# A change to a kernel

A Trainium2 kernel in raw Bass for eight cores. Each change is traced through the code before it is run; then its result is given, and at the end why.

## The kernel

This version passes the check below. Parts that the changes do not touch are left out, as marked.

~~~python
from contextlib import ExitStack
import concourse.bass as bass
import concourse.mybir as mybir
ALU = mybir.AluOpType
ACT = mybir.ActivationFunctionType
AX = mybir.AxisListType
F32 = mybir.dt.float32
F16 = mybir.dt.float16
I32 = mybir.dt.int32
I16 = mybir.dt.int16
P = 128
EPS = 1e-5
INTER = 1376
CORES = 8
def mamba_ffn(nc, ctx_t, x_gate, x_own, win_t, conv_w, conv_b, xproj_t, dt_t, dt_b, a_log, d_skip, lut_rep, shape_c,
              idx_gu, idx_dn, out):
    DM, L = ctx_t.shape
    DI = win_t.shape[1]
    DS = a_log.shape[1]
    DR = dt_t.shape[0]
    KC = conv_w.shape[1]
    NX = xproj_t.shape[1]
    TO, HID = x_own.shape
    ET, KM, TT, ST = DI // P, DM // P, TO // P, HID // P
    OWN = L - TO
    NLUT = 16
    NPAIR = NLUT // 2
    HALF = P // 2
    KG = HID // HALF
    JT = -(-INTER // P)
    NH = 2 * JT
    JD = 5
    NS = NH + JD
    TREE = JT - JD
    GRP = 2
    NGRP = DS // GRP
    DEC_RING = 3
    FAR, EVEN = 2, 6
    HSLOTS = 4
    YSLOTS = 3
    RING = 4
    ACT_LINES = (5, 3, 1, 6, 2, 4, 0)
    LINES = len(ACT_LINES)
    PLANES = NLUT // 2
    def rows(j):
        return min(P, INTER - j * P)
    def width(s):
        return KG * rows(s // 2) if s < NH else 2 * HID
    def gu_col(s):
        return sum(width(t) for t in range(s))
    def units(s):
        return [(c, min(512, width(s) - c)) for c in range(0, width(s), 512)]
    def unit_no(s):
        return sum(len(units(t)) for t in range(s))
    b_d = nc.dram_tensor("b_scratch", [DS, L], F32, kind="Internal").ap()
    ctx = ExitStack()
    with ctx:
        def sem(name):
            return ctx.enter_context(nc.semaphore(name))
        def sb(name, shape, dt=F32, stack=ctx):
            return stack.enter_context(nc.sbuf_tensor(name, shape, dt))
        bank = [ctx.enter_context(nc.psum_tensor(f"bank{i}", [P, 512], F32)) for i in range(8)]
        w_gu = sb("w_gu", [P, 2 * KG * INTER], F16)
        idx_d = sb("idx_d", [P, TREE, HID], I16)
        delta = sb("delta", [P, ET, L])
        du = sb("du", [P, ET, L])
        x1 = sb("x1", [P, TT, HID])
        gz = sb("gz", [P, TT, DI])
        acc_d = sb("acc_d", [P, TT, DI])
        z_t = sb("z_t", [P, TT, DI])
        ct = sb("ct", [P, TT, DS])
        neg_a = sb("neg_a", [P, ET, DS])
        cw = sb("cw", [P, ET, KC])
        vec = sb("vec", [P, 3, ET])
        halves = sb("halves", [P, 2 * ET])
# ... lines 76 to 87 left out
        sc = sb("sc", [P, 8])
        out_scale, tanh_scale = sc[:, 0:1], sc[:, 1:2]
        half = sb("half", [P, ST])
        stats = sb("stats", [P, ST, 6])
# ... lines 92 to 95 left out
        nsc = sb("nsc", [P, 3, TT])
        zn = x1[:].rearrange("p a (b t) -> p (a b) t", t=TO)
        z_tanh = z_t[:].rearrange("p a (b t) -> p (a b) t", t=TO)
        with ExitStack() as before:
            xpad = sb("xpad", [P, ET, L + KC - 1], stack=before)
            conv_diag = sb("conv_diag", [P, 2, KC, P], stack=before)
            warm = sb("warm", [P, 512], F16, stack=before)
            d_diag = sb("d_diag", [P, ET, P], stack=before)
            u_sb = sb("u_sb", [P, ET, L], stack=before)
            v_half = sb("v_half", [P, ET, L], stack=before)
            v_tanh = sb("v_tanh", [P, ET, L], stack=before)
            xg_sb = sb("xg_sb", [P, ST, HID], stack=before)
            xproj_sb = sb("xproj_sb", [P, ET, NX], stack=before)
            dt_sb = sb("dt_sb", [DR, DI], stack=before)
            xdbl = sb("xdbl", [NX, L], stack=before)
            sb("pad", [P, 564], stack=before)
            ctx_sb = sb("ctx_sb", [P, KM, L], stack=before)
            win_sb = sb("win_sb", [P, KM, DI], stack=before)
        with ExitStack() as scanning:
            sb("under_wd", [P, JD * HID], stack=scanning)
            y_part = sb("y_part", [P, YSLOTS, TT, DI], stack=scanning)
            assert TREE * HID == YSLOTS * TT * DI
            h = sb("h", [P, HSLOTS, ET, L], stack=scanning)
            b_rows = sb("b_rows", [P, 2, GRP, L], stack=scanning)
        wd = sb("wd", [P, JT, 2, HID], F16)
        wd_hi, wd_lo = wd[:, :, 0, :], wd[:, :, 1, :]
        pair = sb("pair", [P, 2, NPAIR, HID])
        bit0 = sb("bit0", [P, 2, HID], I16)
        bits = sb("bits", [P, 3, HID], I16)
        sb("rest", [P, HSLOTS * ET * L + 2 * GRP * L - 2 * NPAIR * HID - 5 * HID // 2])
        with ExitStack() as decoding:
            plane = sb("plane", [P, PLANES, 2 * KG * P], F16, stack=decoding)
            idx_in = sb("idx_in", [P, 2, KG * P], I32, stack=decoding)
            idx_s = sb("idx_s", [P, 2, 2 * KG * P], I16, stack=decoding)
        xn = sb("xn", [P, TT, KG, 2, HALF])
        xt_hi = sb("xt_hi", [P, KG, TO], F16)
        xt_lo = sb("xt_lo", [P, KG, TO], F16)
        g_tanh = sb("g_tanh", [P, RING, TO])
        q_gate = sb("q_gate", [P, RING, TO])
        h_hi = sb("h_hi", [P, JT, TO], F16)
        sb("under_planes", [P, PLANES * KG * P - TT * HID * 2 - KG * TO - 2 * RING * TO - JT * TO // 2])
        out_sb = sb("out_sb", [P, TT, HID])
        h_lo = sb("h_lo", [P, JT, TO], F16)
        names = """warm_ready cw_loaded cb_loaded vec_loaded consts_loaded lut_loaded xg_loaded proj_loaded
            x_loaded
            idxd_loaded half_ready halves_ready proj_half pad_zero setup_act diag_ready skip_diag lut_step table_ready xp_ready xpad_ready v_ready
            vh_ready u_ready xdbl_ready xdbl_copied dt_ready abs_ready relu_ready exp_ready w_ready t_ready ln_ready
            lnt_ready delta_ready du_ready ctt_ready ct_ready ud_ready ud_copied zstat zpow zn_ready ztanh_ready
            gz_ready gzt_ready gz_copied b_stored idx_cast planes_ready plane_free unit_ready unit_copied db_done dec_done scan_done
            ht_ready yp_ready y_even y_odd merged accd_done x1_ready fin_stat npow xn_ready xnt_ready xhi_ready
            xlo_ready
            bit0_ready masks_ready pairs_act line_seven picked level wdhi_ready wdlo_ready gu_ready tanh_ready q_ready
            hs_ready hhi_ready hlo_ready dn_ready out_ready out_stored""".split()
        S = {name: sem(name) for name in names}
        idx_loaded = [sem(f"idx_loaded{i}") for i in range(2)]
        in_loaded = [sem(f"in_loaded{k}") for k in range(KM)]
        conv_step = [sem(f"conv_step{i}") for i in range(2)]
        b_loaded = [sem(f"b_loaded{i}") for i in range(2)]
        block = ctx.enter_context(nc.Block())
        DEC_BANK = (0, 1, 2)
        CONV_BANK = (7, 3, 4, 5)
        CONV_PE = 2
        XP_ORDER = (2, 0, 3, 1)
        U_ORDER = (2, 3, 0, 1)
        V_COUNT = {2: 1, 3: 2, 0: 4, 1: 6}
        WARM = 9
        WARM_TURN = 8
        GU_BANK = (7, 0, 1, 2)
        OUT_BANK = (3, 4)
        TURN_BANK = (3, 4)
        DECAY_BANK = (5, 6, 7)
        IN_SCAN = 2
        TILES = (2,) * 10 + (1,) * 5 + (0,)
        SCAN_STEPS = [IN_SCAN + sum(TILES[:n]) for n in range(DS + 1)]
        assert SCAN_STEPS[DS] == NS and all(TILES[:DS - 1])
        def group(s):
            return sum(s >= SCAN_STEPS[n] for n in range(DS))
        def offset(s):
            g = group(s)
            return sum(width(t) for t in range(SCAN_STEPS[g - 1] if g else 0, s))
        def planes_through(g):
            return PLANES * (IN_SCAN + g)
        GATES = ((0,), (1, 2), (3, 4), (5,), (6, 7), (8, 9), (10,))
        assert len(GATES) == TREE + 1 and [j for g in GATES for j in g] == list(range(JT))
        def idx_count(s):
            return sum(16 if t < NH else 32 for t in range(s % 2, s + 1, 2))
        def decay_bank(n, et):
            return bank[DECAY_BANK[(n * ET + et) % DEC_RING]]
        @block.sync
        def _(sp):
            def load_idx(s):
                if s >= 2:
                    sp.wait_ge(S["idx_cast"], s - 1)
                if s < NH:
                    w = width(s)
                    sp.dma_start(idx_in[:, s % 2, 0:w], idx_gu[:, gu_col(s):gu_col(s) + w])\
                        .then_inc(idx_loaded[s % 2], 16)
                else:
                    j = s - NH
                    for side in range(2):
                        sp.dma_start(idx_in[side * HALF:(side + 1) * HALF, s % 2, :].rearrange("p (a h) -> p a h", a=2),
                                     idx_dn[:, j * HID:(j + 1) * HID].rearrange("(a p) h -> p a h", a=2))\
                            .then_inc(idx_loaded[s % 2], 16)
            for k in range(KM):
                sp.dma_start(ctx_sb[:, k, :], ctx_t[k * P:(k + 1) * P, :]).then_inc(in_loaded[k], 16)
                sp.dma_start(win_sb[:, k, :], win_t[k * P:(k + 1) * P, :]).then_inc(in_loaded[k], 16)
            sp.dma_start(xproj_sb[:], xproj_t.rearrange("(t p) k -> p t k", p=P)).then_inc(S["proj_loaded"], 16)
            sp.dma_start(dt_sb[:], dt_t).then_inc(S["proj_loaded"], 16)
            sp.wait_ge(in_loaded[KM - 1], 32)
            load_idx(0)
            sp.dma_start(xg_sb[:], x_gate.rearrange("(s p) h -> p s h", p=P)).then_inc(S["xg_loaded"], 16)
            load_idx(1)
            load_idx(2)
            sp.wait_ge(S["xdbl_copied"], 2)
            sp.dma_start(b_d, xdbl[DR:DR + DS, :]).then_inc(S["b_stored"], 16)
            sp.wait_ge(S["b_stored"], 16)
            sp.wait_ge(S["xp_ready"], ET)
            for g in range(NGRP):
                if g >= 2:
                    for s in range(SCAN_STEPS[(g - 2) * GRP], SCAN_STEPS[(g - 1) * GRP]):
                        if s + 2 < NS:
                            load_idx(s + 2)
                    sp.wait_ge(S["db_done"], (g - 1) * GRP)
                sp.dma_start(b_rows[:, g % 2], b_d[g * GRP:(g + 1) * GRP, :].partition_broadcast(P))\
                    .then_inc(b_loaded[g % 2], 16)
                if g == 1:
                    load_idx(3)
            for s in range(SCAN_STEPS[DS - 2 * GRP], NS - 2):
                load_idx(s + 2)
            sp.wait_ge(S["idx_cast"], NS)
            sp.dma_start(out_sb[:], x_own.rearrange("(c p) h -> p c h", p=P)).then_inc(S["x_loaded"], 16)
            sp.wait_ge(S["out_ready"], 2)
            sp.dma_start(out[0:P, :], out_sb[:, 0, :]).then_inc(S["out_stored"], 16)
            for c in range(2):
                cols = slice(c * (HID // 2), (c + 1) * (HID // 2))
                sp.wait_ge(S["out_ready"], 3 + c)
                sp.dma_start(out[P:TO, cols], out_sb[:, 1, cols]).then_inc(S["out_stored"], 16)
            sp.wait_ge(S["out_stored"], 3 * 16)
        @block.gpsimd
        def _(pool):
            pool.memset(half[:], -0.5).then_inc(S["half_ready"], 1)
            for et in range(ET):
                pool.memset(xpad[:, et, 0:KC - 1], 0.0).then_inc(S["pad_zero"], 1)
            pool.wait_ge(S["cb_loaded"], 16)
            pool.tensor_scalar(cb_half, vec[:, 0, :], 0.5, 1.0, ALU.mult, ALU.mult).then_inc(S["halves_ready"], 1)
            pool.wait_ge(S["proj_loaded"], 32)
            pool.tensor_scalar(xproj_sb[:], xproj_sb[:], 0.5, 1.0, ALU.mult, ALU.mult).then_inc(S["proj_half"], 1)
            pool.wait_ge(S["vec_loaded"], 48)
            pool.tensor_scalar(d_half, vec[:, 2, :], 0.5, 1.0, ALU.mult, ALU.mult).then_inc(S["halves_ready"], 1)
            pool.wait_ge(S["consts_loaded"], 16)
            pool.wait_ge(S["halves_ready"], 2)
            for et in range(ET):
                pool.tensor_scalar(d_diag[:, et, :], ident, d_half[:, et:et + 1], 1.0, ALU.mult, ALU.mult)\
                    .then_inc(S["skip_diag"], 1)
            pool.wait_ge(S["zstat"], ST + 3)
            pool.wait_ge(S["half_ready"], 1)
            pool.tensor_tensor(zsc[:, 2, :], zsc[:, 0, :], half[:], ALU.pow).then_inc(S["zpow"], 1)
            pool.wait_ge(S["zpow"], 1)
            pool.tensor_scalar(zsc[:, 3, :], zsc[:, 2, :], 0.5, 1.0, ALU.mult, ALU.mult).then_inc(S["zpow"], 1)
            pool.wait_ge(S["zpow"], 2)
            for st in range(ST):
                pool.tensor_scalar(zn[:, st, :], xg_sb[:, st, 0:TO], zsc[:, 1, st:st + 1], zsc[:, 3, st:st + 1],
                                   ALU.add, ALU.mult).then_inc(S["zn_ready"], 1)
            pool.dma_start(idx_d[:], idx_dn[:, JD * HID:].rearrange("p (j h) -> p j h", j=TREE)).then_inc(S["idxd_loaded"], 16)
            def state(n):
                g = n // GRP
                if n == 1:
                    pool.wait_ge(S["db_done"], 1)
                else:
                    pool.wait_ge(S["planes_ready"], planes_through(n - 1))
                if n % GRP == 0:
                    pool.wait_ge(b_loaded[g % 2], 16 * (g // 2 + 1))
                if n >= HSLOTS:
                    pool.wait_ge(S["ht_ready"], (n - HSLOTS + 1) * TT)
                pool.tensor_tensor(h[:, n % HSLOTS], du[:],
                                   b_rows[:, g % 2, n % GRP:n % GRP + 1, :].to_broadcast([P, ET, L]),
                                   ALU.mult).then_inc(S["db_done"], 1)
            def add(n):
                pool.wait_ge(S["yp_ready"], (n + 1) * TT)
                if n == 0:
                    pool.wait_ge(S["ud_copied"], TT)
                if n % 2 == 0:
                    if n >= 2:
                        pool.wait_ge(S["y_even"], 16 * (n // 2))
                    pool.dma_start(acc_d[:], y_part[:, n % YSLOTS], accum_op=ALU.add).then_inc(S["y_even"], 16)
                else:
                    if n >= 5:
                        pool.wait_ge(S["y_odd"], 16 * ((n - 3) // 2))
                    pool.dma_start(z_t[:], y_part[:, n % YSLOTS], accum_op=ALU.add).then_inc(S["y_odd"], 16)
            def merge():
                pool.wait_ge(S["yp_ready"], (DS - 1) * TT)
                pool.wait_ge(S["planes_ready"], planes_through(DS - 1))
                pool.wait_ge(S["y_odd"], 16 * (DS // 2 - 2))
                pool.tensor_tensor(z_t[:], z_t[:], y_part[:, (DS - 2) % YSLOTS], ALU.add).then_inc(S["merged"], 1)
                pool.wait_ge(S["merged"], 1)
                pool.wait_ge(S["y_even"], 16 * (DS // 2 - 1))
                pool.tensor_tensor(acc_d[:], acc_d[:], z_t[:], ALU.add).then_inc(S["merged"], 1)
            pool.wait_ge(S["zn_ready"], ST)
            for n in range(1, DS):
                if n == DS - 1:
                    add(n - 2)
                state(n)
                if 2 <= n < DS - 1 and n != 3:
                    add(n - 2)
            merge()
# ... lines 301 to 304 left out
            def low_down(j):
                pool.wait_ge(S["wdhi_ready"], j + 1)
                pool.tensor_tensor(wd_lo[:, JD + j, :], pair[:, j % 2, 0, :], wd_hi[:, JD + j, :], ALU.subtract)\
                    .then_inc(S["wdlo_ready"], 1)
# ... lines 309 to 311 left out
        def _(act):
# ... lines 313 to 316 left out
            with nc.allow_non_contiguous_dma(reason="512 numbers each"):
                act.dma_start(vec[:, 0, :], conv_b.rearrange("(t p) -> p t", p=P)).then_inc(S["cb_loaded"], 16)
                act.wait_ge(in_loaded[KM - 1], 32)
                act.dma_start(vec[:, 1, :], dt_b.rearrange("(t p) -> p t", p=P)).then_inc(S["vec_loaded"], 16)
                act.dma_start(vec[:, 2, :], d_skip.rearrange("(t p) -> p t", p=P)).then_inc(S["vec_loaded"], 16)
            act.dma_start(neg_a[:], a_log.rearrange("(t p) n -> p t n", p=P)).then_inc(S["vec_loaded"], 16)
            def copy_unit(s, i):
                c, w = units(s)[i]
                k = unit_no(s) + i
                act.wait_ge(S["unit_ready"], k + 1)
                if s < NH:
                    act.copy(w_gu[:, gu_col(s) + c:gu_col(s) + c + w], bank[DEC_BANK[k % 3]][:, 0:w])\
                        .then_inc(S["unit_copied"], 1)
                else:
                    r = slice(i * HALF, (i + 1) * HALF)
                    act.copy(wd_hi[r, s - NH, :], bank[DEC_BANK[k % 3]][0:HALF, :])
                    act.copy(wd_lo[r, s - NH, :], bank[DEC_BANK[k % 3]][HALF:P, :]).then_inc(S["unit_copied"], 1)
            def copy_units(s):
                for i in range(len(units(s))):
                    copy_unit(s, i)
            def cast(s):
                act.wait_ge(idx_loaded[s % 2], idx_count(s))
                w, g, c = width(s), group(s), offset(s)
                if g >= 2:
                    act.wait_ge(S["planes_ready"], planes_through(g - 2))
                act.activation(idx_s[:, g % 2, c:c + w], idx_in[:, s % 2, 0:w], ACT.Identity, bias=below)\
                    .then_inc(S["idx_cast"], 1)
            def decay(r):
                n, et = r // ET, r % ET
                if r >= DEC_RING:
                    act.wait_ge(S["scan_done"], r - DEC_RING + 1)
                if n == 0:
                    act.wait_ge(S["delta_ready"], et + 1)
                act.activation(decay_bank(n, et)[:], delta[:, et, :], ACT.Exp,
                               scale=neg_a[:, et, n:n + 1]).then_inc(S["dec_done"], 1)
            def weigh(n):
# ... lines 353 to 355 left out
                if n == 1:
                    act.wait_ge(S["gz_ready"], 1)
                    part = z_t
                else:
                    part = y_part[:, n % YSLOTS]
                if m >= 0 and m % 2 == 0:
                    act.wait_ge(S["y_even"], 16 * (m // 2 + 1))
                if m >= 3 and m % 2 == 1:
                    act.wait_ge(S["y_odd"], 16 * ((m - 1) // 2))
                for tt in range(TT):
                    act.wait_ge(S["ht_ready"], n * TT + tt + 1)
                    act.mul(part[:, tt, :], bank[TURN_BANK[tt]][:], ct[:, tt, n:n + 1]).then_inc(S["yp_ready"], 1)
            for i, et in enumerate(XP_ORDER):
                act.wait_ge(S["xp_ready"], i + 1)
                act.copy(xpad[:, et, KC - 1:], bank[3 + et][:]).then_inc(S["xpad_ready"], 1)
            act.wait_ge(S["consts_loaded"], 16)
            act.wait_ge(S["halves_ready"], 1)
            for i, et in enumerate(U_ORDER):
                if et < CONV_PE:
                    act.wait_ge(S["v_ready"], et + 1)
                    act.activation(delta[:, et, :], bank[CONV_BANK[et]][:], ACT.Identity, bias=vec[:, 0, et:et + 1])\
                        .then_inc(S["vh_ready"], 1)
                    act.activation(v_tanh[:, et, :], bank[CONV_BANK[et]][:], ACT.Tanh, scale=0.5,
                                   bias=cb_half[:, et:et + 1]).then_inc(S["vh_ready"], 1)
                else:
                    act.wait_ge(conv_step[et - CONV_PE], KC)
                    act.activation(v_tanh[:, et, :], delta[:, et, :], ACT.Tanh, scale=0.5).then_inc(S["vh_ready"], 1)
                if i == 0:
# ... lines 384 to 390 left out
            for et in range(ET):
                act.wait_ge(S["dt_ready"], et + 1)
                act.wait_ge(S["u_ready"], U_ORDER.index(et) + 1)
                act.activation(v_half[:, et, :], bank[CONV_BANK[et]][:], ACT.Abs, bias=vec[:, 1, et:et + 1])\
                    .then_inc(S["abs_ready"], 1)
                act.activation(delta[:, et, :], bank[CONV_BANK[et]][:], ACT.Relu, bias=vec[:, 1, et:et + 1])\
                    .then_inc(S["relu_ready"], 1)
                act.wait_ge(S["abs_ready"], et + 1)
# ... lines 399 to 416 left out
            for n in range(DS):
                for r in range(n * ET + DEC_RING, (n + 1) * ET):
                    decay(r)
                if n and TILES[n] == 1:
                    cast(SCAN_STEPS[n])
                if n:
                    own = range(SCAN_STEPS[n - 1], SCAN_STEPS[n])
                    for s in own:
                        for k in range(len(units(s))):
                            if (s, k) != (own[0], 0):
                                copy_unit(s, k)
                            if (s, k) == (own[0], 1) and TILES[n] == 2:
                                cast(SCAN_STEPS[n] + 1)
                if n == 0:
# ... lines 431 to 446 left out
            def line(j, k):
                if j >= 2 and k == 6:
                    act.wait_ge(S["picked"], 2 * (j - 1))
                if j >= 2 and k == 4:
                    act.wait_ge(S["level"], j - 1)
                if j >= 2 and k == 0:
                    act.wait_ge(S["wdlo_ready"], j - 1)
                act.activation(pair[:, j % 2, k, :], bit0[:, j % 2, :], ACT.Identity, scale=lut_d[:, k:k + 1],
                               bias=lut_all[:, 2 * k:2 * k + 1]).then_inc(S["pairs_act"], 1)
            def high_down(j):
                act.wait_ge(S["level"], j + 1)
                if j == 0:
                    act.wait_ge(S["scan_done"], DS * ET)
                    act.wait_ge(S["merged"], 2)
                act.copy(wd_hi[:, JD + j, :], pair[:, j % 2, 0, :]).then_inc(S["wdhi_ready"], 1)
            def gate(j):
                r = rows(j)
                act.wait_ge(S["gu_ready"], j + 1)
                if j >= RING:
                    act.wait_ge(S["q_ready"], j - RING + 1)
                act.activation(g_tanh[0:r, j % RING, :], bank[GU_BANK[j % 4]][0:r, 0:TO], ACT.Tanh,
                               scale=tanh_scale[0:r, :]).then_inc(S["tanh_ready"], 1)
            def high_h(j):
                r = rows(j)
                act.wait_ge(S["hs_ready"], j + 1)
                act.copy(h_hi[0:r, j, :], q_gate[0:r, j % RING, :]).then_inc(S["hhi_ready"], 1)
# ... lines 473 to 503 left out
        def _(dve):
            dve.memset(warm[:], 0.0).then_inc(S["warm_ready"], 1)
            dve.wait_ge(S["consts_loaded"], 16)
            dve.wait_ge(S["cw_loaded"], 16)
            dve.tensor_tensor(conv_diag[:].rearrange("p e k c -> p (e k) c"),
                              ident.unsqueeze(1).broadcast_to([P, CONV_PE * KC, P]),
                              cw[:, 0:CONV_PE, :].rearrange("p e k -> p (e k)").unsqueeze(2)
                              .broadcast_to([P, CONV_PE * KC, P]), ALU.mult).then_inc(S["diag_ready"], 1)
            step = S["lut_step"]
            dve.wait_ge(S["lut_loaded"], 16)
            dve.tensor_reduce(sc[:, 2:3], lut_in[:, NLUT // 2:], AX.X, ALU.max, apply_absolute_value=True)\
                .then_inc(step, 1)
            dve.wait_ge(step, 1)
# ... lines 517 to 529 left out
            dve.wait_ge(step, 7)
            dve.tensor_scalar(out_scale, sc[:, 4:5], lut_i[:, 0:1].bitcast(F32), 2.0 ** -5, ALU.mult, ALU.mult)\
                .then_inc(step, 1)
            twos = lut_all.rearrange("p (j two) -> p j two", two=2)
# ... lines 534 to 544 left out
            def planes(g, first, last, qs=range(PLANES)):
                w = sum(width(s) for s in range(first, last))
                c = offset(first)
                dve.wait_ge(S["idx_cast"], last)
                for q in qs:
                    if g and q + 1 < PLANES:
                        dve.wait_ge(S["plane_free"], (PLANES - 1) * (g - 1) + q + 1)
                    elif g:
                        dve.wait_ge(S["unit_ready"], unit_no(SCAN_STEPS[g - 1]))
                    dve.tensor_scalar(plane[:, q, c:c + w], idx_s[:, g % 2, c:c + w], float(q), None,
                                      ALU.is_equal).then_inc(S["planes_ready"], 1)
            def take(i):
                et = U_ORDER[i]
                dve.wait_ge(S["vh_ready"], V_COUNT[et])
                dve.scalar_tensor_tensor(u_sb[:, et, :], v_tanh[:, et, :], 1.0, delta[:, et, :],
                                         ALU.add, ALU.mult).then_inc(S["u_ready"], 1)
            dve.wait_ge(S["pad_zero"], ET)
            dve.wait_ge(S["cb_loaded"], 16)
            for et in range(CONV_PE, ET):
                dve.wait_ge(S["xpad_ready"], XP_ORDER.index(et) + 1)
                dve.tensor_scalar(delta[:, et, :], xpad[:, et, 0:L], cw[:, et, 0:1], vec[:, 0, et:et + 1],
                                  ALU.mult, ALU.add).then_inc(conv_step[et - CONV_PE], 1)
                for k in range(1, KC):
                    dve.wait_ge(conv_step[et - CONV_PE], k)
                    dve.scalar_tensor_tensor(delta[:, et, :], xpad[:, et, k:k + L], cw[:, et, k:k + 1],
                                             delta[:, et, :], ALU.mult, ALU.add).then_inc(conv_step[et - CONV_PE], 1)
            take(0)
            take(1)
# ... lines 573 to 587 left out
            def rounding(et):
                dve.wait_ge(S["w_ready"], et + 1)
                dve.scalar_tensor_tensor(v_tanh[:, et, :], v_tanh[:, et, :], 1.0, v_half[:, et, :],
                                         ALU.subtract, ALU.subtract).then_inc(S["t_ready"], 1)
            def finish_delta(et):
                dve.wait_ge(S["t_ready"], et + 1)
                dve.wait_ge(S["relu_ready"], et + 1)
                dve.tensor_tensor(delta[:, et, :], delta[:, et, :], v_tanh[:, et, :], ALU.subtract)\
                    .then_inc(S["lnt_ready"], 1)
                dve.wait_ge(S["ln_ready"], et + 1)
                dve.wait_ge(S["lnt_ready"], et + 1)
                dve.tensor_tensor(delta[:, et, :], delta[:, et, :], du[:, et, :], ALU.add)\
                    .then_inc(S["delta_ready"], 1)
            def delta_u(et):
                dve.wait_ge(S["delta_ready"], et + 1)
                dve.scalar_tensor_tensor(du[:, et, :], delta[:, et, :], 0.5, u_sb[:, et, :],
                                         ALU.mult, ALU.mult).then_inc(S["du_ready"], 1)
# ... lines 605 to 617 left out
            def scans(n):
                dve.wait_ge(S["db_done"], n + 1)
                for et in range(ET):
                    dve.wait_ge(S["dec_done"], n * ET + et + 1)
                    dve.tensor_tensor_scan(h[:, n % HSLOTS, et, :], decay_bank(n, et)[:],
                                           h[:, n % HSLOTS, et, :], 0.0, ALU.mult, ALU.add).then_inc(S["scan_done"], 1)
# ... lines 624 to 630 left out
            def lowest_bit(j):
                if j == 0:
                    dve.wait_ge(S["idxd_loaded"], 16)
                    dve.wait_ge(S["db_done"], DS)
                if j >= 2:
                    dve.wait_ge(S["pairs_act"], (j - 1) * LINES)
                    dve.wait_ge(S["line_seven"], j - 1)
                dve.tensor_scalar(bit0[:, j % 2, :], idx_d[:, j, :], 1, None, ALU.bitwise_and)\
                    .then_inc(S["bit0_ready"], 1)
            def line_seven(j):
                dve.wait_ge(S["bit0_ready"], j + 1)
                if j < 2:
                    dve.wait_ge(S["ht_ready"], (DS - 2 + 2 * j) * TT)
                else:
                    dve.wait_ge(S["picked"], 2 * (j - 2) + 1)
                dve.tensor_scalar(pair[:, j % 2, NPAIR - 1, :], bit0[:, j % 2, :], lut_d[:, NPAIR - 1:NPAIR],
                                  lut_all[:, NLUT - 2:NLUT - 1], ALU.mult, ALU.add).then_inc(S["line_seven"], 1)
            def mask(j, i):
                if j >= 1:
                    if i < 2:
                        dve.wait_ge(S["picked"], 2 * (j - 1) + i + 1)
                    else:
                        dve.wait_ge(S["level"], j)
                dve.tensor_scalar(bits[:, i, :], idx_d[:, j, :], 2 << i, None, ALU.bitwise_and)\
                    .then_inc(S["masks_ready"], 1)
            def select(j, i):
                k = NPAIR >> (i + 1)
                dst = pair[:, j % 2].rearrange("p (k two r) w -> p k two r w", two=2, r=1 << i)
                if i == 0:
                    dve.wait_ge(S["pairs_act"], (j + 1) * LINES)
                    dve.wait_ge(S["line_seven"], j + 1)
                else:
                    dve.wait_ge(S["picked"], 2 * j + i)
                dve.wait_ge(S["masks_ready"], 3 * j + i + 1)
                dve.copy_predicated(dst[:, :, 0, 0, :], bits[:, i:i + 1, :].to_broadcast([P, k, HID]),
                                    dst[:, :, 1, 0, :]).then_inc(S["level"] if i == 2 else S["picked"], 1)
                if i == 0 and j:
                    for k in GATES[j - 1]:
                        low_h(k)
                if i == 0 and j + 2 < TREE:
                    if j:
                        lowest_bit(j + 2)
                    line_seven(j + 2)
                if i and j + 1 < TREE:
                    mask(j + 1, i - 1)
                if i == 2 and j + 1 < TREE:
                    mask(j + 1, 2)
            def gate(j):
                r = rows(j)
                dve.wait_ge(S["tanh_ready"], j + 1)
                if j >= RING:
                    dve.wait_ge(S["hlo_ready"], j - RING + 1)
                dve.scalar_tensor_tensor(q_gate[0:r, j % RING, :], g_tanh[0:r, j % RING, :], 1.0,
                                         bank[GU_BANK[j % 4]][0:r, 0:TO], ALU.add, ALU.mult).then_inc(S["q_ready"], 1)
                dve.wait_ge(S["q_ready"], j + 1)
                dve.scalar_tensor_tensor(q_gate[0:r, j % RING, :], bank[GU_BANK[j % 4]][0:r, TO:2 * TO], 2.0 ** -42,
                                         q_gate[0:r, j % RING, :], ALU.mult, ALU.mult).then_inc(S["hs_ready"], 1)
            def low_h(j):
                r = rows(j)
                dve.wait_ge(S["hhi_ready"], j + 1)
                dve.tensor_tensor(h_lo[0:r, j, :], q_gate[0:r, j % RING, :], h_hi[0:r, j, :], ALU.subtract)\
                    .then_inc(S["hlo_ready"], 1)
# ... lines 693 to 697 left out
            for tt in range(TT):
                step = 6 * tt
                dve.wait_ge(S["ht_ready"], (DS - 1) * TT + tt + 1)
                dve.scalar_tensor_tensor(acc_d[:, tt, :], bank[TURN_BANK[tt]][:], ct[:, tt, DS - 1:DS],
                                         acc_d[:, tt, :], ALU.mult, ALU.add).then_inc(S["accd_done"], 1)
                dve.wait_ge(S["accd_done"], tt + 1)
                dve.tensor_tensor(x1[:, tt], acc_d[:, tt], gz[:, tt], ALU.mult).then_inc(S["fin_stat"], 1)
                dve.wait_ge(S["fin_stat"], step + 1)
                dve.tensor_tensor(x1[:, tt], x1[:, tt], out_sb[:, tt], ALU.add).then_inc(S["fin_stat"], 1)
                dve.wait_ge(S["fin_stat"], step + 2)
                dve.bn_stats(stats2[:, tt, :], x1[:, tt, :]).then_inc(S["fin_stat"], 1)
                dve.wait_ge(S["fin_stat"], step + 3)
                dve.bn_aggr(mv2[:, tt, :], stats2[:, tt, :]).then_inc(S["fin_stat"], 1)
                dve.wait_ge(S["fin_stat"], step + 4)
                dve.tensor_scalar(nsc[:, 0, tt:tt + 1], mv2[:, tt, 1:2], EPS, 2.0 ** -16, ALU.add, ALU.mult)\
                    .then_inc(S["fin_stat"], 1)
                dve.tensor_scalar(nsc[:, 1, tt:tt + 1], mv2[:, tt, 0:1], -1.0, None, ALU.mult)\
                    .then_inc(S["fin_stat"], 1)
                if tt == 0:
                    lowest_bit(1)
            dve.wait_ge(S["unit_ready"], unit_no(NS))
            for tt in range(TT):
                dve.wait_ge(S["npow"], tt + 1)
                dve.tensor_scalar(xn[:, tt], x1[:, tt].rearrange("p (g w) -> p g w", w=HALF).unsqueeze(2)
                                  .broadcast_to([P, KG, 2, HALF]), nsc[:, 1, tt:tt + 1], nsc[:, 2, tt:tt + 1],
                                  ALU.add, ALU.mult).then_inc(S["xn_ready"], 1)
                if tt == 0:
                    for i in range(3):
                        mask(0, i)
                    line_seven(0)
            line_seven(1)
            lowest_bit(2)
            for g in range(KG // 2):
                dve.wait_ge(S["xhi_ready"], g + 1)
                dve.tensor_tensor(xt_lo[:, 2 * g:2 * g + 2, :], bank[3 + g][:].rearrange("p (a t) -> p a t", t=TO),
                                  xt_hi[:, 2 * g:2 * g + 2, :], ALU.subtract).then_inc(S["xlo_ready"], 1)
            for j in range(TREE):
                for i in range(3):
                    select(j, i)
                for i in GATES[j]:
                    gate(i)
            for i in GATES[TREE - 1]:
                low_h(i)
            for i in GATES[TREE]:
                gate(i)
                low_h(i)
            for c in range(2 * TT):
                tt, cols = c // 2, slice((c % 2) * (HID // 2), (c % 2 + 1) * (HID // 2))
                dve.wait_ge(S["dn_ready"], tt + 1)
                dve.scalar_tensor_tensor(out_sb[:, tt, cols], bank[OUT_BANK[tt]][:, cols], out_scale, x1[:, tt, cols],
                                         ALU.mult, ALU.add).then_inc(S["out_ready"], 1)
        @block.tensor
        def _(pe):
            def decode(s):
                g, c0 = group(s), offset(s)
                for i, (c, w) in enumerate(units(s)):
                    k = unit_no(s) + i
                    last = s + 1 == SCAN_STEPS[g] and i + 1 == len(units(s))
                    if k >= 3:
                        pe.wait_ge(S["unit_copied"], k - 2)
                    for q in range(PLANES):
                        if i == 0 and g and s == SCAN_STEPS[g - 1]:
                            pe.wait_ge(S["planes_ready"], planes_through(g - 1) + q + 1)
                        if i == 0 and g == 0:
                            pe.wait_ge(S["planes_ready"], s * PLANES + q + 1)
                        if s == 0 and i == 0:
                            pe.wait_ge(S["table_ready"], 1)
                        m = pe.matmul(bank[DEC_BANK[k % 3]][:, 0:w], table[:, q, :], plane[:, q, c0 + c:c0 + c + w],
                                      start=(q == 0), stop=(q == PLANES - 1))
                        if last and q + 1 < PLANES:
                            m.then_inc(S["plane_free"], 1)
                    m.then_inc(S["unit_ready"], 1)
            pe.wait_ge(S["warm_ready"], 1)
            for _ in range(WARM):
                pe.matmul(bank[0][:], warm[:, 0:P], warm[:], start=True, stop=True)
            for k in range(KM):
                pe.wait_ge(in_loaded[k], 32)
                for et in XP_ORDER:
                    m = pe.matmul(bank[3 + et][:], win_sb[:, k, et * P:(et + 1) * P], ctx_sb[:, k, :],
                                  start=(k == 0), stop=(k == KM - 1))
                    if k == KM - 1:
                        m.then_inc(S["xp_ready"], 1)
            pe.wait_ge(S["pad_zero"], ET)
            for et in range(CONV_PE):
                pe.wait_ge(S["diag_ready"], 1)
                pe.wait_ge(S["xpad_ready"], XP_ORDER.index(et) + 1)
                for k in range(KC):
                    m = pe.matmul(bank[CONV_BANK[et]][:], conv_diag[:, et, k, :], xpad[:, et, k:k + L],
                                  start=(k == 0), stop=(k == KC - 1))
                m.then_inc(S["v_ready"], 1)
            pe.wait_ge(S["proj_loaded"], 32)
            pe.wait_ge(S["proj_half"], 1)
            pe.wait_ge(S["xpad_ready"], ET)
            for i, et in enumerate(U_ORDER):
                pe.wait_ge(S["u_ready"], i + 1)
                m = pe.matmul(bank[6][0:NX, :], xproj_sb[:, et, :], u_sb[:, et, :],
                              start=(i == 0), stop=(i == ET - 1))
            m.then_inc(S["xdbl_ready"], 1)
            pe.wait_ge(S["xdbl_copied"], 2)
            for et in range(ET):
                if et < CONV_PE:
                    pe.wait_ge(S["vh_ready"], V_COUNT[et])
                pe.matmul(bank[CONV_BANK[et]][:], dt_sb[:, et * P:(et + 1) * P], xdbl[0:DR, :],
                          start=True, stop=True).then_inc(S["dt_ready"], 1)
            for tt in range(TT):
                m = pe.transpose(bank[6][:, tt * NX:(tt + 1) * NX], xdbl[:, OWN + tt * P:OWN + (tt + 1) * P],
                                 ident[0:NX, 0:NX])
            m.then_inc(S["ctt_ready"], 1)
            decode(0)
            pe.wait_ge(S["skip_diag"], ET)
            pe.wait_ge(S["u_ready"], ET)
            pe.wait_ge(S["relu_ready"], ET)
            for tt in range(TT):
                for et in range(ET):
                    m = pe.matmul(bank[TURN_BANK[tt]][:, et * P:(et + 1) * P], u_sb[:, et, OWN + tt * P:OWN + (tt + 1) * P],
                                  d_diag[:, et, :], start=True, stop=True)
                m.then_inc(S["ud_ready"], 1)
            decode(1)
            def turn_gate(tt):
                pe.wait_ge(S["gz_ready"], 1)
                pe.wait_ge(S["yp_ready"], tt + 1)
                for st in range(ST):
                    m = pe.transpose(bank[TURN_BANK[tt]][:, st * P:(st + 1) * P], zn[:, st, tt * P:(tt + 1) * P], ident)
                m.then_inc(S["gzt_ready"], 1)
            def turn(n):
                for tt in range(TT):
                    if n == 0:
                        pe.wait_ge(S["ud_copied"], tt + 1)
                    elif n == 1:
                        pe.wait_ge(S["gz_copied"], tt + 1)
                    else:
                        pe.wait_ge(S["yp_ready"], (n - 1) * TT + tt + 1)
                    for et in range(ET):
                        if tt == 0:
                            pe.wait_ge(S["scan_done"], n * ET + et + 1)
                        m = pe.transpose(bank[TURN_BANK[tt]][:, et * P:(et + 1) * P],
                                         h[:, n % HSLOTS, et, OWN + tt * P:OWN + (tt + 1) * P], ident)
                    m.then_inc(S["ht_ready"], 1)
            for n in range(DS):
                turn(n)
                for s in range(SCAN_STEPS[n], SCAN_STEPS[n + 1]):
                    decode(s)
                if n == 0:
                    for tt in range(TT):
                        turn_gate(tt)
            pe.wait_ge(S["accd_done"], TT)
            for _ in range(WARM_TURN):
                pe.matmul(bank[GU_BANK[0]][:], table[:, 0, :], table[:, 0:4, :].rearrange("p q c -> p (q c)"),
                          start=True, stop=True)
            for tt in range(TT):
                pe.wait_ge(S["xn_ready"], tt + 1)
                for g in range(KG // 2):
                    for a in range(2):
                        m = pe.matmul(bank[3 + g][:, (a * TT + tt) * P:(a * TT + tt + 1) * P],
                                      xn[:, tt, 2 * g + a].rearrange("p two w -> p (two w)"), ident, is_transpose=True,
                                      start=(tt == 0 and a == 0), stop=(tt == TT - 1 and a == 1))
                    if tt == TT - 1:
                        m.then_inc(S["xnt_ready"], 1)
            def gate_up(j):
                r = rows(j)
                if j == 0:
                    pe.wait_ge(S["unit_copied"], unit_no(NS))
                if j >= 4:
                    pe.wait_ge(S["hs_ready"], j - 3)
                both = ((xt_hi, S["xhi_ready"]), (xt_lo, S["xlo_ready"]))
                if j == 0:
                    order = [(part, g, i) for i in range(2) for part in range(2) for g in range(KG)]
                else:
                    order = [(part, g, i) for part in range(2) for g in range(KG) for i in range(2)]
                for k, (part, g, i) in enumerate(order):
                    v, ready = both[i]
                    c0 = gu_col(2 * j + part)
                    if j == 0 and part == 0:
                        pe.wait_ge(ready, g // 2 + 1)
                    m = pe.matmul(bank[GU_BANK[j % 4]][0:r, part * TO:(part + 1) * TO],
                                  w_gu[:, c0 + g * r:c0 + (g + 1) * r], v[:, g, :],
                                  start=(k == 0), stop=(k + 1 == len(order)), skip_group_check=True)
                m.then_inc(S["gu_ready"], 1)
            def down(j, tt):
                r = rows(j)
                toks = slice(tt * P, (tt + 1) * P)
                for i, (v, w) in enumerate(((h_hi, wd_hi), (h_lo, wd_hi), (h_hi, wd_lo))):
                    m = pe.matmul(bank[OUT_BANK[tt]][:], v[0:r, j, toks], w[0:r, j, :],
                                  start=(j == 0 and i == 0), stop=(j == JT - 1 and i == 2))
                if j == JT - 1:
                    m.then_inc(S["dn_ready"], 1)
            def down_waits(j):
                pe.wait_ge(S["hlo_ready"], j + 1)
                if j >= JD:
                    pe.wait_ge(S["wdlo_ready"], j - JD + 1)
                if j == 0:
                    pe.wait_ge(S["xlo_ready"], KG // 2)
            for j in range(JT):
                gate_up(j)
                if j >= 4:
                    down_waits(j - 4)
                    for tt in range(TT):
                        down(j - 4, tt)
            for tt in range(TT):
                for j in range(JT - 4, JT):
                    if tt == 0:
                        down_waits(j)
                    down(j, tt)
def build(nc, shapes):
    args = [nc.dram_tensor(f"in_{k}", shape, dt, kind="ExternalInput").ap() for k, shape, dt in shapes]
    out = nc.dram_tensor("out_0", [256, 512], F32, kind="ExternalOutput").ap()
    mamba_ffn(nc, *args, out)
def kernel(x, ctx_1024, L0_xattn_in_proj_w, L0_xattn_conv_w, L0_xattn_conv_b, L0_xattn_x_proj_w,
           L0_xattn_dt_proj_w, L0_xattn_dt_proj_b, L0_xattn_A_log, L0_xattn_D, L0_ffn_lut,
           L0_ffn_gate_idx, L0_ffn_up_idx, L0_ffn_down_idx):
    import numpy as np
    import concourse.bacc as bacc
    from concourse.bass_utils import run_bass_kernel_spmd
    part, half = 128, 64
    def lay(a):
        return np.ascontiguousarray(np.asarray(a))
    x, ctx = lay(x), lay(ctx_1024)
    nb, tokens, hid = x.shape
    own = tokens // 2
    gate, up, down = lay(L0_ffn_gate_idx), lay(L0_ffn_up_idx), lay(L0_ffn_down_idx)
    inter = gate.shape[0]
    blocks = []
    for j in range(0, inter, part):
        for w in (gate, up):
            tile = w[j:j + part]
            blocks.append(tile.reshape(-1, hid // half, half).transpose(2, 1, 0).reshape(half, -1))
    gu = np.concatenate(blocks, axis=1)
    idx_gu = lay(np.concatenate([gu, gu], axis=0))
    n_tiles = -(-inter // part)
    padded = np.zeros((n_tiles * part, hid), down.dtype)
    padded[:inter] = down.T
    idx_dn = lay(padded.reshape(n_tiles, part, hid).transpose(1, 0, 2).reshape(part, -1))
    lut = lay(L0_ffn_lut)
    nl = lut.shape[0] // 2
    lut_rep = lay(np.concatenate([np.concatenate([np.tile(lut[:nl], (half, 1)), np.tile(lut[nl:], (half, 1))], axis=0),
                                  np.tile(lut, (part, 1))], axis=1))
    p = np.arange(part)
    shape_c = np.zeros((part, 2 * part + 2), np.float32)
    shape_c[:, :part] = p[:, None] == p[None, :]
    shape_c[:, part:2 * part] = (p[:, None] % half) == (p[None, :] % half)
    shape_c[:, 2 * part] = -nl * (p // half)
    shared = {
        "win_t": lay(np.asarray(L0_xattn_in_proj_w).T), "conv_w": lay(L0_xattn_conv_w), "conv_b": lay(L0_xattn_conv_b),
        "xproj_t": lay(np.asarray(L0_xattn_x_proj_w).T), "dt_t": lay(np.asarray(L0_xattn_dt_proj_w).T),
        "dt_b": lay(L0_xattn_dt_proj_b), "a_log": lay(L0_xattn_A_log), "d_skip": lay(L0_xattn_D),
        "lut_rep": lut_rep, "idx_gu": idx_gu, "idx_dn": idx_dn,
    }
    names = ["ctx_t", "x_gate", "x_own", "win_t", "conv_w", "conv_b", "xproj_t", "dt_t", "dt_b", "a_log", "d_skip",
             "lut_rep", "shape_c", "idx_gu", "idx_dn"]
    in_maps = []
    for core in range(2 * nb):
        b, h = divmod(core, 2)
        window = np.zeros_like(ctx[b])
        window[(1 - h) * own:] = ctx[b, :(1 + h) * own]
        cols = np.concatenate([np.arange(h * own, (h + 1) * own), np.arange((1 - h) * own, (2 - h) * own)])
        core_c = shape_c.copy()
        core_c[:, -1] = h
        arrays = dict(shared, ctx_t=lay(window.T), x_gate=lay(x[b][:, cols]), x_own=lay(x[b, h * own:(h + 1) * own]),
                      shape_c=core_c)
        in_maps.append({f"in_{k}": arrays[k] for k in names})
# ... lines 958 to 961 left out
    for core in range(2 * nb):
# ... lines 963 to 966 left out
~~~

## The check

Each version is built for the chip and then run in the instruction-level simulator with its race detector on. The run must end, and the outputs must be finite and agree with the reference within bounds. A version can fail by a data race, a semaphore race, a deadlock, NaN or inf, wrong values, a read of memory that it has not written, or a refusal by the build. The simulator fills memory that was never written with NaN and refuses most reads of bytes that still belong to an earlier tile. The race detector takes semaphore waits and drains, with what follows from them, as order. Queue order serves between TensorE's matmuls and transposes, except in the row-tile case below; on another engine it does not order a compute instruction's write after an earlier compute instruction's read, whatever the distance. It also counts as data races, when nothing orders them, two engines on one PSUM bank and 32-partition quadrant, reads included; two matmuls from different row tiles of one tiling mode into one bank and quadrant; and two Pool instructions in which different Q7 cores both read or both write the same 16 partitions, the cores being counted from each operand's start partition. A wait on an engine's compute instruction covers its earlier compute instructions. Most reads of SBUF or PSUM bytes last written under another tensor's name are refused, padding included.

## Change 1, to the kernel above

~~~diff
--- before.py
+++ after.py
@@ -161,7 +161,7 @@
         WARM = 9
         WARM_TURN = 8
         GU_BANK = (7, 0, 1, 2)
-        OUT_BANK = (3, 4)
+        OUT_PART = ((3, 0, 0, HID), (4, 1, 0, HID // 2), (5, 1, HID // 2, HID))
         TURN_BANK = (3, 4)
         DECAY_BANK = (5, 6, 7)
         IN_SCAN = 2
@@ -224,11 +224,11 @@
                 load_idx(s + 2)
             sp.wait_ge(S["idx_cast"], NS)
             sp.dma_start(out_sb[:], x_own.rearrange("(c p) h -> p c h", p=P)).then_inc(S["x_loaded"], 16)
-            sp.wait_ge(S["out_ready"], 2)
+            sp.wait_ge(S["out_ready"], 1)
             sp.dma_start(out[0:P, :], out_sb[:, 0, :]).then_inc(S["out_stored"], 16)
             for c in range(2):
                 cols = slice(c * (HID // 2), (c + 1) * (HID // 2))
-                sp.wait_ge(S["out_ready"], 3 + c)
+                sp.wait_ge(S["out_ready"], 2 + c)
                 sp.dma_start(out[P:TO, cols], out_sb[:, 1, cols]).then_inc(S["out_stored"], 16)
             sp.wait_ge(S["out_stored"], 3 * 16)
         @block.gpsimd
@@ -741,10 +741,10 @@
             for i in GATES[TREE]:
                 gate(i)
                 low_h(i)
-            for c in range(2 * TT):
-                tt, cols = c // 2, slice((c % 2) * (HID // 2), (c % 2 + 1) * (HID // 2))
-                dve.wait_ge(S["dn_ready"], tt + 1)
-                dve.scalar_tensor_tensor(out_sb[:, tt, cols], bank[OUT_BANK[tt]][:, cols], out_scale, x1[:, tt, cols],
+            for part in range(3):
+                b, tt, c0, c1 = OUT_PART[part]
+                dve.wait_ge(S["dn_ready"], part + 1)
+                dve.scalar_tensor_tensor(out_sb[:, tt, c0:c1], bank[b][:, 0:c1 - c0], out_scale, x1[:, tt, c0:c1],
                                          ALU.mult, ALU.add).then_inc(S["out_ready"], 1)
         @block.tensor
         def _(pe):
@@ -770,21 +770,32 @@
             pe.wait_ge(S["warm_ready"], 1)
             for _ in range(WARM):
                 pe.matmul(bank[0][:], warm[:, 0:P], warm[:], start=True, stop=True)
-            for k in range(KM):
+            def project(k, et):
+                m = pe.matmul(bank[3 + et][:], win_sb[:, k, et * P:(et + 1) * P], ctx_sb[:, k, :],
+                              start=(k == 0), stop=(k == KM - 1))
+                if k == KM - 1:
+                    m.then_inc(S["xp_ready"], 1)
+            def convolve(et, ks):
+                if 0 in ks:
+                    pe.wait_ge(S["diag_ready"], 1)
+                    pe.wait_ge(S["xpad_ready"], XP_ORDER.index(et) + 1)
+                for k in ks:
+                    m = pe.matmul(bank[CONV_BANK[et]][:], conv_diag[:, et, k, :], xpad[:, et, k:k + L],
+                                  start=(k == 0), stop=(k == KC - 1))
+                if KC - 1 in ks:
+                    m.then_inc(S["v_ready"], 1)
+            for k in range(KM - 1):
                 pe.wait_ge(in_loaded[k], 32)
                 for et in XP_ORDER:
-                    m = pe.matmul(bank[3 + et][:], win_sb[:, k, et * P:(et + 1) * P], ctx_sb[:, k, :],
-                                  start=(k == 0), stop=(k == KM - 1))
-                    if k == KM - 1:
-                        m.then_inc(S["xp_ready"], 1)
+                    project(k, et)
+            pe.wait_ge(in_loaded[KM - 1], 32)
+            for et in XP_ORDER[:ET - 1]:
+                project(KM - 1, et)
             pe.wait_ge(S["pad_zero"], ET)
-            for et in range(CONV_PE):
-                pe.wait_ge(S["diag_ready"], 1)
-                pe.wait_ge(S["xpad_ready"], XP_ORDER.index(et) + 1)
-                for k in range(KC):
-                    m = pe.matmul(bank[CONV_BANK[et]][:], conv_diag[:, et, k, :], xpad[:, et, k:k + L],
-                                  start=(k == 0), stop=(k == KC - 1))
-                m.then_inc(S["v_ready"], 1)
+            convolve(0, range(0, 2))
+            project(KM - 1, XP_ORDER[ET - 1])
+            convolve(0, range(2, KC))
+            convolve(1, range(KC))
             pe.wait_ge(S["proj_loaded"], 32)
             pe.wait_ge(S["proj_half"], 1)
             pe.wait_ge(S["xpad_ready"], ET)
@@ -873,11 +884,12 @@
                                   w_gu[:, c0 + g * r:c0 + (g + 1) * r], v[:, g, :],
                                   start=(k == 0), stop=(k + 1 == len(order)), skip_group_check=True)
                 m.then_inc(S["gu_ready"], 1)
-            def down(j, tt):
+            def down(j, part):
                 r = rows(j)
+                b, tt, c0, c1 = OUT_PART[part]
                 toks = slice(tt * P, (tt + 1) * P)
                 for i, (v, w) in enumerate(((h_hi, wd_hi), (h_lo, wd_hi), (h_hi, wd_lo))):
-                    m = pe.matmul(bank[OUT_BANK[tt]][:], v[0:r, j, toks], w[0:r, j, :],
+                    m = pe.matmul(bank[b][:, 0:c1 - c0], v[0:r, j, toks], w[0:r, j, c0:c1],
                                   start=(j == 0 and i == 0), stop=(j == JT - 1 and i == 2))
                 if j == JT - 1:
                     m.then_inc(S["dn_ready"], 1)
@@ -891,13 +903,13 @@
                 gate_up(j)
                 if j >= 4:
                     down_waits(j - 4)
-                    for tt in range(TT):
-                        down(j - 4, tt)
-            for tt in range(TT):
+                    for part in range(3):
+                        down(j - 4, part)
+            for part in range(3):
                 for j in range(JT - 4, JT):
-                    if tt == 0:
+                    if part == 0:
                         down_waits(j)
-                    down(j, tt)
+                    down(j, part)
 def build(nc, shapes):
     args = [nc.dram_tensor(f"in_{k}", shape, dt, kind="ExternalInput").ap() for k, shape, dt in shapes]
     out = nc.dram_tensor("out_0", [256, 512], F32, kind="ExternalOutput").ap()
~~~

### Trace

1. Inventory, in diff order.
- `OUT_BANK = (3, 4)` becomes `OUT_PART`, three tuples of (bank, tt, c0, c1) on banks 3, 4, 5.
- sync: the `out_ready` thresholds go from 2, 3, 4 to 1, 2, 3, before the stores of `out_sb`.
- vector tail: three `scalar_tensor_tensor` of widths 512, 256, 256 instead of four of 256. They touch `dn_ready`, `out_ready`, `out_sb`, `x1`.
- tensor front: `project` and `convolve` helpers. The last projection (k = KM-1, et = 1, bank 4) moves between taps 0..1 and taps 2.. of the et 0 convolution (bank 7). It touches `xp_ready`, `v_ready`, `xpad_ready`, `diag_ready`, `pad_zero`.
- tensor `down(j, part)`: the output is `bank[b][:, 0:c1 - c0]` and the weights are `w[0:r, j, c0:c1]`.
- tensor loops: three parts in the main loop and in the tail.

2. Order of the projections. `XP_ORDER = (2, 0, 3, 1)`, so `XP_ORDER[:ET - 1]` is 2, 0, 3 and the deferred one is 1. The value ET = 4 follows from `XP_ORDER` and the banks 3..6. For k = KM-1, `xp_ready` rises to 1, 2, 3 for banks 5, 3, 6, then to 4 for bank 4. ACT waits for `i + 1` and copies `bank[3 + et]` in the same order, so each count still names the right bank. Every et gets k = 0..KM-1 exactly once, and bank 4 starts at k = 0.

3. Can PE now block before the fourth `xp_ready` on something that needs it? PE waits for `pad_zero` ET, and Pool's first instructions are memsets with no wait. It waits for `diag_ready` 1; DVE's diagonal needs `consts_loaded` and `cw_loaded`. The issue of those two loads is in left-out lines, before ACT's printed `act.wait_ge(in_loaded[KM - 1], 32)` as far as the printed streams allow. It waits for `xpad_ready` `XP_ORDER.index(0) + 1` = 2. ACT reaches 2 after `xp_ready` 1 and 2, already issued by PE. ACT blocks on `xp_ready` 4 only at its fourth trip. `convolve(1, ...)` needs `xpad_ready` 4 and is issued after `project(KM - 1, 1)`. No cycle in the printed waits.

4. PSUM groups at the front. Bank 7 is opened by tap 0 with `start=True`, then bank 4 receives its last matmul without start, then bank 7 gets taps 2 and onward. The PSUM page of the Trainium skill states that `first_mm` clears only the bank containing the output, so bank 7's start leaves bank 4's bits set and the partial sum survives. While bank 4 is written, ACT may be copying bank 6, never 4, since the bank 4 copy waits for `xp_ready` 4. Convolution 1 writes bank 3 after `xpad_ready` 4, which covers ACT's read of bank 3 at count 2.

5. The helper conditions with KC taps. `convolve(0, range(0, 2))` takes the waits; `convolve(0, range(2, KC))` has no 0 and takes none, but queue order on PE follows the first half. `KC - 1 in ks` is true in the second half for KC of 3 or more, giving `v_ready` 1; `convolve(1, range(KC))` gives 2. Does KC reach 3? It is read from an input shape that is not printed; a first half containing KC-1 would need KC = 2 or less, against the usual four taps of this layer. With four taps, the increments are 1 and 2, as ACT's `et + 1` expects.

6. Who overwrites `win_sb` and `ctx_sb` while the delayed projection still reads them? The words per partition up to `pad`, with L = HID = 512 and NX = 64 assumed, are 2060+1024+256+512+2048+2048+2048+2048+256+512+512+564 = 13888, about where `ctx_sb` starts. `b_rows` spans 13824..15872, and `plane` starts at 15872 (5632+8192+512+768+768) and ends at 24064. Both can lie on the two input buffers.
- `b_rows`: sync runs `sp.wait_ge(S["xp_ready"], ET)` first, which includes the delayed matmul.
- `plane`: the convolution on DVE waits only for `xpad_ready` 3, which would not cover it. The printed code then has `take(0)`, waiting for `vh_ready` 1. ACT issues that tanh after its loop with `act.wait_ge(S["xp_ready"], i + 1)` up to 4. So planes written after `take(0)` are ordered behind the delayed projection. The `planes` definition precedes these lines, but no call stands between it and `take(0)`; the calls are in left-out lines after it.
- `idx_in` starts at 24064. With KM = 8, `win_sb` ends at 13888+8192 = 22080, below it; its load waits only for `in_loaded`, so its safety is one of address and the diff moves no address.

7. Coverage through `v_ready`. A consumer waiting for `v_ready` 1 earlier had all projections behind it. The delayed one stands before taps 2.., so it is still in front of the increment. PE's later reuse of bank 4 for `dt_sb` (et 2) follows `pe.wait_ge(S["xpad_ready"], ET)`.

8. Bank 5 as an output bank: what was there before `down(0, 2)`? Three users exist. Decay on bank 5 is read by the scans, and `turn(DS - 1)` on PE waits for `scan_done` up to 64. The transposes of `xn` write `bank[3 + g]`, g = 0..3, thus banks 3..6. DVE reads them for `xt_lo` after `xhi_ready` g+1, incrementing `xlo_ready`. `down_waits(0)` demands `xlo_ready` KG // 2 = 4, which covers g = 2 on DVE and, through `xhi_ready`, on ACT. `GU_BANK` is 7, 0, 1, 2, disjoint from 3, 4, 5. Left-out ACT lines 473 to 503 cannot be checked for another reader.

9. Accumulation in three parts. j = 0: i = 0 starts bank 3, then 4, then 5; each start clears only its own bank. Middle, j = 5: no start, nine matmuls, three per bank. Last, j = 10: r = 96, `w[0:96, 10, 256:512]` has 256 columns for `bank[5][:, 0:256]`; stationary is `v[0:96, 10, 128:256]`. Shapes agree. Each output column receives the same three products per j as before, so the values do not change. `dn_ready` increments once per part, at j = 10, to 1, 2, 3.

10. Tail waits. Part 0 runs `down_waits(j)` for j = 7..10, needing `hlo_ready` 11 at most and `wdlo_ready` 6. Parts 1 and 2 follow in PE order and need nothing more. DVE reaches `low_h(10)` before its first `dn_ready` wait, so there is no cycle.

11. DVE tail. Part 0 reads `bank[3][:, 0:512]` (one bank, one PSUM tensor operand) and `x1[:, 0, 0:512]`, legal. Part 1 reads bank 4 while PE may write bank 5; part 2 reads `bank[5][:, 0:256]` into columns 256..511. The offset on the PSUM side is zero in both places, matching `down`. Is DVE ever on a bank that PE still writes? `dn_ready` part+1 comes from the last matmul of that bank, so this closes.

12. Stores. `out_ready` 1 means `out_sb[:, 0, :]` is whole; the store reads it while DVE writes only `[:, 1, ...]`. c = 0 waits for 2 (columns 0..255), c = 1 waits for 3 (256..511). Total increments are 3, matching the highest wait, and `out_stored` still ends at 48. The earlier DVE read of `out_sb` in the `x1` addition was waited for with `fin_stat` step+2.

13. Names. `part`, `b` and `tt` are local to the engine functions, and `gate_up` binds its own `part`. No printed line still uses `OUT_BANK`.

14. Weighing. The riskiest new accesses are the delayed read of `win_sb`/`ctx_sb`, under `plane` if KM = 8, closed by ACT's `xp_ready` wait ahead of `vh_ready`, and bank 5 in `down(0, 2)`, closed by `pe.wait_ge(S["xlo_ready"], KG // 2)`. No fault was found; the remaining doubt lies in left-out lines. The forecast is that the version passes.

Verdict before the run: it passes the check (chance of passing: 94 in 100).

### Result

The version passed the check. It also gave the right result on a Trainium2 chip.

## Why change 1 passed

A near version failed with a data race:

~~~text
PsumBankConflict: PSUM bank conflict (core 0): DVE READ(bank4) and the earlier PE WRITE(bank4) both use PSUM bank 4, partitions 0-31, and nothing orders them: the earlier instruction is PE instruction #1065 and engine DVE is only synchronized with PE instructions through #1053.
Prior Instruction I-3115 :  PE Matmult out=[dt.float32@bank4_set+256:[[512, 128], [1, 256]]] in=[dt.float16@wd_set+11008:[[11264, 96], [1, 256]], dt.float16@h_hi_set+2688:[[2816, 96], [1, 128]]] start_tensor_calc=False stop_tensor_calc=True tile_size=(128, 128) tile_position=(0, 0)  update:S[dn_ready]++1
[cut]
~~~

From that version to this one (the hunks that bear on the fault; one other is left out):

~~~diff
--- before.py
+++ after.py
@@ -162,5 +162,5 @@
         WARM_TURN = 8
         GU_BANK = (7, 0, 1, 2)
-        OUT_BANK = (3, 4)
+        OUT_PART = ((3, 0, 0, HID), (4, 1, 0, HID // 2), (5, 1, HID // 2, HID))
         TURN_BANK = (3, 4)
         DECAY_BANK = (5, 6, 7)
@@ -742,8 +742,8 @@
                 gate(i)
                 low_h(i)
-            for c in range(2 * TT):
-                tt, cols = c // 2, slice((c % 2) * (HID // 2), (c % 2 + 1) * (HID // 2))
-                dve.wait_ge(S["dn_ready"], 1 if tt == 0 else c)
-                dve.scalar_tensor_tensor(out_sb[:, tt, cols], bank[OUT_BANK[tt]][:, cols], out_scale, x1[:, tt, cols],
+            for part in range(3):
+                b, tt, c0, c1 = OUT_PART[part]
+                dve.wait_ge(S["dn_ready"], part + 1)
+                dve.scalar_tensor_tensor(out_sb[:, tt, c0:c1], bank[b][:, 0:c1 - c0], out_scale, x1[:, tt, c0:c1],
                                          ALU.mult, ALU.add).then_inc(S["out_ready"], 1)
         @block.tensor
@@ -885,10 +885,11 @@
                                   start=(k == 0), stop=(k + 1 == len(order)), skip_group_check=True)
                 m.then_inc(S["gu_ready"], 1)
-            def down(j, tt, cols=slice(0, HID)):
+            def down(j, part):
                 r = rows(j)
+                b, tt, c0, c1 = OUT_PART[part]
                 toks = slice(tt * P, (tt + 1) * P)
                 for i, (v, w) in enumerate(((h_hi, wd_hi), (h_lo, wd_hi), (h_hi, wd_lo))):
-                    m = pe.matmul(bank[OUT_BANK[tt]][:, cols], v[0:r, j, toks], w[0:r, j, cols],
-                                  start=(j == 0 and i == 0), stop=(j == JT - 1 and i == 2), skip_group_check=True)
+                    m = pe.matmul(bank[b][:, 0:c1 - c0], v[0:r, j, toks], w[0:r, j, c0:c1],
+                                  start=(j == 0 and i == 0), stop=(j == JT - 1 and i == 2))
                 if j == JT - 1:
                     m.then_inc(S["dn_ready"], 1)
@@ -903,12 +904,11 @@
                 if j >= 4:
                     down_waits(j - 4)
-                    for tt in range(TT):
-                        down(j - 4, tt)
-            for j in range(JT - 4, JT):
-                down_waits(j)
-                down(j, 0)
-            for c in range(2):
+                    for part in range(3):
+                        down(j - 4, part)
+            for part in range(3):
                 for j in range(JT - 4, JT):
-                    down(j, 1, slice(c * (HID // 2), (c + 1) * (HID // 2)))
+                    if part == 0:
+                        down_waits(j)
+                    down(j, part)
 def build(nc, shapes):
     args = [nc.dram_tensor(f"in_{k}", shape, dt, kind="ExternalInput").ap() for k, shape, dt in shapes]
~~~

The easiest place to break is the end of the down product. DVE evacuates the first 256 columns of the second token tile while PE still accumulates the last 256.

The near version did this inside one bank. Its tail called `down(j, 1, slice(c * (HID // 2), (c + 1) * (HID // 2)))`, and DVE read after `dve.wait_ge(S["dn_ready"], 1 if tt == 0 else c)`, which is 2 for c = 2. The message's write starts at `bank4_set+256`, the second half. DVE was synchronized through PE instruction #1053, and the conflicting write is #1065. The difference of 12 matches four j times three products. The DVE read is likely the one of columns 0 to 255.

The rule is in the message and in the PSUM page of the Trainium skill: two engines on one bank and 32-partition quadrant conflict even at disjoint columns.

`OUT_PART = ((3, 0, 0, HID), (4, 1, 0, HID // 2), (5, 1, HID // 2, HID))` moves the second half to bank 5. `dve.wait_ge(S["dn_ready"], part + 1)` then waits for the last write of exactly the bank being read. Bank 5 is free by then, because `down_waits(0)` waits for `xlo_ready` 4.

The trace in hindsight. The forecast was right. Step 11 decided it: part 1 reads bank 4 while PE may write bank 5, and each `dn_ready` count belongs to the last matmul of its bank. Step 8 says "Three users exist" for bank 5. In fact the `et` 2 projection (`bank[3 + et]`) and the `et` 3 `dt_sb` product (`CONV_BANK[3]`) use it too, both long before `down(0, 2)`. The sums of step 6 recount to 13888, 13824, 15872, 24064 and 22080. Step 3 guesses where `cw_loaded` and the constants are issued. Step 5 assumes four taps, step 6 assumes L, NX and KM, and step 8 leaves ACT's hidden lines open. The pass shows that the check found no fault behind these doors for the tested shapes, and the correct chip run is reported separately.

To carry over. When a matmul output is split so that one part is evacuated while PE accumulates another, check that the parts lie in different PSUM banks or 32-partition quadrants, not only in disjoint columns. Check also that each wait counts the last matmul of the bank being read.
